# A change to a kernel

A Trainium2 kernel in raw Bass. Each change is traced through the code before it is run; then its result is given, and at the end why.

## The inputs

From the reference program:

~~~python
kernel_name = 'mk_hybrid_d2_jaxref_r8_6a40ac'
~~~

The reference program's inputs, by name, type and shape:

~~~text
L0_attn_a_x: float32 [1, 2048, 128]
L0_attn_a_W_r: float32 [128, 128]
L0_attn_a_W_k: float32 [128, 128]
L0_attn_a_W_v: float32 [128, 128]
L0_attn_a_W_w: float32 [128, 128]
L0_attn_a_W_o: float32 [128, 128]
L0_attn_a_u: float32 [16, 8]
L0_attn_a_tm_r: float32 [128]
L0_attn_a_tm_k: float32 [128]
L0_attn_a_tm_v: float32 [128]
L0_attn_a_tm_w: float32 [128]
L0_attn_a_ln_w: float32 [8]
L0_attn_a_ln_b: float32 [8]
L0_attn_b_W_qkv: float32 [384, 128]
L0_attn_b_W_out: float32 [128, 128]
L0_ffn_Wg: float32 [128, 8]
L0_ffn_bg: float32 [8]
L0_ffn_W1: float32 [8, 128, 256]
L0_ffn_b1: float32 [8, 256]
L0_ffn_W2: float32 [8, 256, 128]
L0_ffn_b2: float32 [8, 128]
L1_attn_a_W_q: float32 [128, 128]
L1_attn_a_W_k: float32 [128, 128]
L1_attn_a_W_v: float32 [128, 128]
L1_attn_a_b_q: float32 [128]
L1_attn_a_b_k: float32 [128]
L1_attn_a_b_v: float32 [128]
L1_attn_b_wq: float32 [128, 1024]
L1_attn_b_wk_down: float32 [128, 64]
L1_attn_b_wv_down: float32 [128, 64]
L1_attn_b_wk_up: float32 [32, 128]
L1_attn_b_wv_up: float32 [32, 128]
L1_attn_b_wo: float32 [1024, 128]
L1_ffn_W1: float32 [128, 512]
L1_ffn_b1: float32 [512]
L1_ffn_W2: float32 [512, 128]
L1_ffn_b2: float32 [128]
L1_ffn_ln_gamma: float32 [128]
L1_ffn_ln_beta: float32 [128]
L1_ffn_Wr: float32 [128, 8]
L1_ffn_br: float32 [8]
~~~

## The kernel

This version passes the check below. Parts that the changes do not touch are left out, as marked.

~~~python
from contextlib import ExitStack
import numpy as np
import concourse.bass as bass
from concourse import mybir
F32 = mybir.dt.float32
BF16 = mybir.dt.bfloat16
I32 = mybir.dt.int32
ALU = mybir.AluOpType
ACT = mybir.ActivationFunctionType
AX = mybir.AxisListType
RADD = bass.bass_isa.ReduceOp.add
P = 128
T = 2048
NT = T // P
CH = 512
NC = T // CH
TPC = CH // P
# ... lines 18 to 47 left out
class Kernel:
    def __init__(self, nc, ctx, dram):
# ... lines 50 to 53 left out
        self.H = sb("H", [P, NT, P])
        self.HT = sb("HT", [P, 1 + T])
# ... lines 56 to 64 left out
        self.ones_col = self.cst[:, 4 * P:4 * P + 32]
# ... lines 66 to 71 left out
        self.PS = ctx.enter_context(nc.psum_tensor("PS", [P, 8, CH], F32))
# ... lines 73 to 77 left out
    def bank(self, b, cols=CH):
        return self.PS[:, b, 0:cols]
N_CST = 5 + 8 + 2
class NormMemory:
    def __init__(self, k):
# ... lines 83 to 86 left out
        self.uses = 0
# ... lines 88 to 92 left out
        self.steps = k.sem("ln_steps")
# ... lines 94 to 101 left out
class CausalMemory:
    def __init__(self, k):
        self.first = [k.sem(f"first{b}") for b in range(2)]
        self.second = [k.sem(f"second{b}") for b in range(2)]
        self.stored_lo = k.sem("stored_lo")
        self.stored_hi = k.sem("stored_hi")
        self.filled = k.sem("filled")
        self.constants = k.sem("constants")
# ... lines 110 to 113 left out
        self.uses = self.constant_count = self.rest_count = self.rounded_count = 0
        self.first_count = self.second_count = 0
        self.lo_count = self.hi_count = 0
class RouterMemory:
    def __init__(self, k):
# ... lines 119 to 122 left out
        self.steps = k.sem("router_steps")
        self.uses = self.step_count = 0
        self.p = k.sb("rt_p", [P, NT, 8])
        self.a = k.sb("rt_a", [P, NT, 1])
        self.left = k.sb("rt_left", [P, NT, 8])
        self.sel = k.sb("rt_sel", [P, 2, NT, 8])
class LayerNorm(Stage):
    def __init__(self, k, src, dst, dst_t, src_ready, gamma=None, beta=None, banks=(0, 1, 2, 3)):
# ... lines 131 to 133 left out
        self.use = self.mem.uses
        self.mem.uses += 1
        self.ready = self.mem.ready
        self.ahead = 0
    def statistics(self, v, n, tiles):
        for i in range(tiles):
            v.bn_stats(self.mem.stats[:, bass.ds(n + i, 1), :], self.src[:, bass.ds(n + i, 1), :]) \
                .then_inc(self.mem.steps, 1)
# ... lines 142 to 146 left out
    def vector(self, v):
# ... lines 148 to 152 left out
        for n in range(NT):
            v.wait_ge(m.steps, first + n + 1)
# ... lines 155 to 157 left out
        v.reciprocal(m.rstd[:, :], m.sd[:, :]).then_inc(m.steps, 1)
        v.wait_ge(m.steps, first + NT + 1)
# ... lines 160 to 185 left out
class Setup(Stage):
    STEPS = 13
    def __init__(self, k):
# ... lines 189 to 195 left out
        self.steps = k.sem("setup_steps")
# ... lines 197 to 200 left out
        k.w0 = sb("w0", [P, 8, 256])
        k.w0b = sb("w0b", [P, 8, 2, P])
# ... lines 203 to 239 left out
    def loads(self):
        k, d = self.k, self.k.d
        out = []
        def load(dst, src):
            out.append((dst, src))
# ... lines 245 to 258 left out
        early, out = out, []
# ... lines 260 to 262 left out
        load(k.w0[:, :, :], d["L0_ffn_W1"].rearrange("e d h -> d e h"))
        for e in range(8):
            load(k.w0b[:, e, :, :], d["L0_ffn_W2"][e].rearrange("(m p) d -> p m d", p=P))
# ... lines 266 to 280 left out
        return early, out
    def sync(self, sp):
        sp.dma_start(self.k.X[:, :, :], self.k.d["L0_attn_a_x"][0].rearrange("(n p) d -> p n d", p=P)) \
            .then_inc(self.loaded_x, 16)
        early, rest = self.loads()
        for dst, src in early:
# ... lines 287 to 289 left out
    def gpsimd(self, g):
# ... lines 291 to 295 left out
        g.memset(k.HT[:, 0:1], 0.0).then_inc(self.zeroed, 1)
# ... lines 297 to 306 left out
    def copies(self, v):
        k, ch = self.k, Chain(v, self.steps)
# ... lines 309 to 327 left out
class LaterWeights(Stage):
# ... lines 329 to 349 left out
    def tensor(self, pe):
# ... lines 351 to 355 left out
        for ins_, _ in self.groups():
# ... lines 357 to 376 left out
    def scalar(self, act):
        k, s = self.k, self.setup
        n = 0
        for _, out in self.groups():
# ... lines 381 to 394 left out
    def vector(self, v):
        k, s, ch = self.k, self.setup, Chain(v, self.setup.steps, self.setup.STEPS)
# ... lines 397 to 413 left out
class Perturb:
    def __init__(self, k):
        self.k = k
        sb = k.sb
        self.steps = k.sem("perturb_steps")
# ... lines 419 to 424 left out
        self.below = sb("pbelow", [P, 2, 2, CH])
# ... lines 426 to 437 left out
    def gpsimd(self, g):
        k = self.k
        ch = Chain(g, self.steps)
# ... lines 441 to 449 left out
        for out, src in ((self.a[:, 0, :], k.w1[:, 0, :]), (self.a[:, 1, :], w2), (self.ab[:, :], k.b1[:, 0, :]),
                         (self.ac[:, :], k.b1col[:, 0:1])):
            low = self.below[:, 0, 0, 0:src.shape[-1]]
# ... lines 453 to 455 left out
        g.sem_clear(self.steps)
        with g.Fori(0, 31):
            ch = Chain(g, self.steps)
# ... lines 459 to 461 left out
            for s in range(2):
                for w in range(2):
                    ch.mark(g.tensor_scalar(self.below[:, w, s, :], self.a[:, w, :], tr[:, 2 * w + s:2 * w + s + 1],
# ... lines 465 to 467 left out
            bl = self.below[:, :, :, :].rearrange("p w s n -> p (w s) n")
# ... lines 469 to 480 left out
            g.sem_clear(self.steps)
        ch = Chain(g, self.steps)
        th = self.found[:, :].bitcast(F32)
        for i, (a, src, out) in enumerate(((self.a[:, 0, :], k.w1[:, 0, :], k.w1[:, 1, :]),
# ... lines 485 to 488 left out
            low = self.below[:, 0, 0, 0:w]
            top = self.below[:, 0, 1, 0:w]
            one = self.below[:, 1, 0, 0:w]
# ... lines 492 to 508 left out
class PerturbedRows(Stage):
    def __init__(self, perturb):
        self.perturb = perturb
    def gpsimd(self, g):
        self.perturb.gpsimd(g)
        g.wait_ge(self.perturb.ready, 16)
    def vector(self, v):
        self.perturb.split_b2(v)
class Rwkv(Stage):
    STEPS0, STEPS = 4, 7
    tiles_ahead = NT - TPC
    def __init__(self, k, ht, ln):
# ... lines 521 to 543 left out
        self.steps = s("steps")
# ... lines 545 to 561 left out
    def vector(self, v):
# ... lines 563 to 633 left out
        turn(0, Chain(v, self.steps), False)
        with v.Fori(1, NC) as c:
            turn(c, Chain(v, self.steps, c * self.STEPS + self.STEPS0 - self.STEPS), True)
        ch = Chain(v, self.steps, (NC - 1) * self.STEPS + self.STEPS0)
# ... lines 638 to 734 left out
class Experts(Stage):
# ... lines 736 to 750 left out
    def tensor(self, pe):
        k, E, M = self.k, self.E, self.M
        uses = E * M // 4
# ... lines 754 to 759 left out
        def turn(c, first):
            x = self.ht[:, bass.ds(1 + c * CH, CH)]
            def hidden(e):
                for m in range(M):
                    b, n = (e * M + m) % 4, (e * M + m) // 4
                    pe.wait_ge(self.hid_used[b], self.hid0 + c * uses + n)
                    pe.matmul(k.bank(b), self.w1(e, m), x, start=True, stop=True).then_inc(self.hid[b], 1)
            def output(e):
# ... lines 768 to 772 left out
                for m in range(M):
                    q, n = (e * M + m) % 4, (e * M + m) // 4
                    pe.wait_ge(self.hid_used[q], self.hid0 + c * uses + n + 1)
# ... lines 776 to 791 left out
    def scalar(self, s):
        k, E, M = self.k, self.E, self.M
        uses = E * M // 4
        for sem, val in self.needs:
            s.wait_ge(sem, val)
        def turn(c):
            for e in range(E):
                s.wait_ge(self.out[e % 2], self.out0 + c * (E // 2) + e // 2)
                for m in range(M):
                    b, n = (e * M + m) % 4, (e * M + m) // 4
                    s.wait_ge(self.hid[b], self.hid0 + c * uses + n + 1)
# ... lines 803 to 835 left out
class Router(Stage):
    def __init__(self, k, name, ht, ln, w, bias, top2):
        self.k, self.ht, self.ln, self.w, self.bias, self.top2 = k, ht, ln, w, bias, top2
        m = k.router_mem
        self.logits, self.shifted, self.exps, self.steps, self.read = m.logits, m.shifted, m.exps, m.steps, m.read
        self.nth, self.step0 = m.uses + 1, m.step_count
        m.uses += 1
# ... lines 843 to 856 left out
    def vector(self, v):
        k, m, ch = self.k, self.k.router_mem, Chain(v, self.steps, self.step0)
# ... lines 859 to 876 left out
        order = k.cst[:, CST_ORDER:CST_ORDER + 8].rearrange("p (a e) -> p a e", a=1).broadcast_to(full)
        ch(v.tensor_copy(m.left[:, :, :], m.p[:, :, :]))
        for r in range(2):
            sel = m.sel[:, r, :, :]
            ch(v.tensor_reduce(m.a[:, :, :], m.left[:, :, :], AX.X, ALU.max))
            ch(v.tensor_tensor(sel, m.left[:, :, :], col(m.a[:, :, :]), ALU.is_equal))
            ch(v.tensor_tensor(sel, sel, order, ALU.mult))
            ch(v.tensor_reduce(m.a[:, :, :], sel, AX.X, ALU.max))
            ch(v.tensor_tensor(sel, sel, col(m.a[:, :, :]), ALU.is_equal))
            if r == 0:
                ch(v.scalar_tensor_tensor(m.left[:, :, :], sel, -2.0, m.left[:, :, :], ALU.mult, ALU.add))
# ... lines 888 to 894 left out
class CausalHeads(Stage):
# ... lines 896 to 898 left out
    def __init__(self, k, name, ln, quads, sources, blocks, rows, kheads, value_w, vheads, vdim, scale, wout,
                 scratch, rotate, summed, rate, order, early, homes=None):
        self.k, self.name, self.ln, self.NQ = k, name, ln, quads
        self.sources, self.blocks, self.rows, self.kheads = sources, blocks, rows, kheads
        self.value_w, self.vheads, self.vdim, self.scale = value_w, vheads, vdim, scale
        self.wout, self.scratch, self.rotate, self.summed = wout, scratch, rotate, summed
        self.rate = rate
        self.order, self.early, self.homes = order, early, homes
        self.index = dict((gc, n) for n, gc in enumerate(order))
        self.NP = 1 + max(b[0] for b in blocks[0])
        s = lambda n: k.sem(name + "_" + n)
# ... lines 910 to 913 left out
        self.steps = s("steps")
        m, ns = k.causal_mem, len(sources)
        self.filled, self.constants = m.filled, m.constants
        self.first, self.second, self.stored_lo, self.stored_hi = m.first, m.second, m.stored_lo, m.stored_hi
        self.vproj, self.values, self.rests, self.rounded = m.vproj, m.values, m.rests, m.rounded
        self.use, self.constants0 = m.uses, m.constant_count
        self.first0, self.second0 = m.first_count, m.second_count
        self.lo0, self.hi0 = m.lo_count, m.hi_count
        m.first_count += 16 * self.loads_of([0]) * early // 2
        m.second_count += 16 * self.loads_of(range(1, self.NP)) * early // 2
# ... lines 924 to 926 left out
        m.uses += 1
        self.n_constants = NC * (2 if rotate else 1)
        m.constant_count += self.n_constants
        m.rest_count += NC * ns * (2 if rotate else 1)
        m.rounded_count += NC * ns * 2
        self.stacked = [s(f"stacked{b}") for b in range(2)]
        if summed:
            self.added = [s("added_g"), s("added_v")]
        else:
            self.sums_in = s("sums_in")
            self.inverted = s("inverted")
            self.sums_out = s("sums_out")
        self.ring_full = [s(f"ring_full{b}") for b in range(self.R)]
        self.ring_free = [s(f"ring_free{b}") for b in range(self.R)]
        self.maxima = s("maxima")
        self.max_rows = [s(f"max_rows{b}") for b in range(2)]
        self.scores = [s(f"scores{p}") for p in range(2)]
        self.exps = [s(f"exps{p}") for p in range(2)]
        self.weighted = s("weighted")
        self.moved = s("moved")
        self.normed = s("normed")
        self.ready = s("ready")
        self.starts = [0]
        for _, c in order:
            self.starts.append(self.starts[-1] + (c + 1) * TPC)
        self.total = self.starts[-1]
        self.plan = self.make_plan()
    def alloc(self, ctx):
        sb = lambda n, sh, dt=F32: self.k.sb(self.name + "_" + n, sh, dt, ctx)
        self.Q = sb("Q", [P, 2, 4, self.NP, T], BF16)
# ... lines 957 to 963 stand in the diff
        self.negT = sb("negT", [3 * 4 * TPC, 2, P], BF16)
        self.O = sb("O", [P, 2, CH])
        self.On = sb("On", [P, 2, CH])
        self.rec = sb("rec", [P, CH])
        self.sums = None if self.summed else sb("sums", [P, 4 * CH // P])
# ... lines 969 to 979 stand in the diff
                self.y = self.k.sb(self.name + "_y", [P, CH], F32, c)
                self.tab = self.k.sb(self.name + "_tab", [P, 2, T], F32, c)
    def chunk_maxima(self, g, c):
        items = []
        for i in range(TPC):
            for kc in range(c + 1):
                share = 1 if kc < c else TPC // (i + 1)
                items += [("max", g, c, i, kc, tuple(range(j, j + share))) for j in range(0, 4, share)]
        return items
    def make_plan(self):
        total = self.total
        items, due = [], []
        for n, (g, c) in enumerate(self.order):
            items += self.chunk_maxima(g, c)
            due.append((self.starts[n], len(items)))
        def wanted(u):
            late = max(min(d, np.ceil(d - self.rate * max(0, first - self.AHEAD - u))) for first, d in due)
            steady = (due[-1][1] - start) * u / (due[-1][0] - self.AHEAD)
            return int(min(len(items), max(late, start + steady)))
        start = 0
        start = wanted(0)
        steps = [[] for _ in range(total + 7)]
        turn_at = dict((d, self.order[i]) for i, (u, d) in enumerate(due))
        up_front, pending = [], []
        done = 0
# ... lines 1005 to 1024 stand in the diff
                steps[end + 6].append(("sum", g, c))
                steps[end + 7].append(("out", g, c))
        plan = [(None, it) for it in up_front]
        for u, mine in enumerate(steps):
            a, b = (len(mine) + 3) // 4, (len(mine) + 1) // 2
            ring = lambda part: [(None, it) for it in part]
            if u < total:
                plan.append((u, "scores0"))
            plan += ring(mine[:a])
            if u < total:
                plan.append((u, "scores1"))
            plan += ring(mine[a:b])
            if 1 <= u <= total:
                plan.append((u - 1, "weighted"))
            plan += [(u, relay[1:]) for relay in relays if relay[0] == u]
            plan += ring(mine[b:])
        return plan
    def ring_bank(self, ring):
        return ring % self.R, ring // self.R
    def unit(self, u):
        n = max(i for i in range(len(self.order)) if self.starts[i] <= u)
        g, c = self.order[n]
        kj = u - self.starts[n]
        q0 = max(0, kj - c * TPC) * P
        return g, c, kj, q0
    def chunk(self, g, c):
        return self.index[g, c]
    def tensor(self, pe):
        k, ns = self.k, len(self.sources)
        pe.wait_ge(self.ln.ready, self.ln.all_ready)
        for c in range(NC):
            for i, (w, partner) in enumerate(self.sources):
                if c:
                    pe.wait_ge(self.rests, self.rests0 + (c - 1) * ns * (2 if self.rotate else 1) + i + 1)
                h = k.HT[:, 1 + c * CH:1 + (c + 1) * CH]
# ... lines 1060 to 1064 left out
            if c == 0:
                pe.wait_ge(self.filled, self.use + 1)
                for n in range(NT):
                    at = n % TPC * P
                    ins = pe.matmul(k.PS[:, 4 + n // TPC, at:at + self.value_w.shape[-1]],
                                    k.HT[:, 1 + n * P:1 + (n + 1) * P], self.value_w, start=True, stop=True)
# ... lines 1071 to 1074 left out
        for u, item in self.plan:
# ... lines 1076 to 1079 left out
            elif item == "weighted":
                self.pe_weighted(pe, u)
            elif u is None:
                b, uses = self.ring_bank(ring)
                pe.wait_ge(self.ring_free[b], uses)
                self.pe_item(pe, item, 5 + b).then_inc(self.ring_full[b], 1)
                ring += 1
    def pe_item(self, pe, item, bank):
        k, kind = self.k, item[0]
        if kind == "max":
            _, g, c, i, kc, heads = item
            n = self.chunk(g, c)
            if n < self.early:
                pe.wait_ge(self.first[n % 2], self.first_done(n))
            else:
                pe.wait_ge(self.stacked[g % 2], 16 * self.stack_dmas * ((g + 1) // 2))
            w = CH if kc < c else (i + 1) * P
            q0 = c * CH + i * P
            for x, j in enumerate(heads):
                at = x * w
                ins = pe.matmul(k.PS[:, bank, at:at + w], self.Q[0:self.rows, g % 2, j, 0, q0:q0 + P],
                                self.K[0:self.rows, g % 2, j % self.kheads, 0, kc * CH:kc * CH + w],
                                start=True, stop=kc < c)
                if kc == c:
                    ins = pe.matmul(k.PS[:, bank, at + w - P:at + w], k.identb[:, :], k.mask_qk[:, :],
                                    start=False, stop=True)
            return ins
        if kind == "turn":
            _, g, c = item
            n = self.chunk(g, c)
            pe.wait_ge(self.maxima, n + 1)
            return pe.transpose(k.PS[:, bank, :].bitcast(BF16)[0:3 * 4 * TPC, 0:P],
                                self.negp[:, n % 2, :, :, :].rearrange("p j r i -> p (j r i)"), k.identb[:, :])
        if kind == "sum":
            _, g, c = item
            n = self.chunk(g, c)
            if self.summed:
# ... lines 1117 to 1123 stand in the diff
            return pe.matmul(k.bank(bank), k.den_rope, self.O[:, n % 2, :], start=True, stop=True)
        _, g, c = item
        n = self.chunk(g, c)
        pe.wait_ge(self.normed, n + 1)
        for i in range(TPC):
            ins = pe.matmul(k.PS[:, bank, i * P:(i + 1) * P], self.On[:, n % 2, i * P:(i + 1) * P],
                            self.wout[:, g, :], start=True, stop=True)
        return ins
    def first_unit(self, n):
        return self.starts[n]
    def pe_scores(self, pe, u, p):
        k = self.k
        g, c, kj, q0 = self.unit(u)
        n = self.chunk(g, c)
        if p == 0 and kj == 0:
            pe.wait_ge(self.max_rows[n % 2], 16 * 4 * (n // 2 + 1))
            if n < self.early and self.NP > 1:
                pe.wait_ge(self.second[n % 2], self.second_done(n))
        if u == 0:
            pe.wait_ge(self.split, NC * len(self.sources))
        pe.wait_ge(self.exps[p], u)
        for j in (2 * p, 2 * p + 1):
            diag = kj >= c * TPC
            for m in range(self.NP):
                r = self.rows + (3 if m == 0 else 0)
                ins = pe.matmul(k.PS[:, j, q0:CH], self.K[0:r, g % 2, j % self.kheads, m, kj * P:(kj + 1) * P],
                                self.Q[0:r, g % 2, j, m, c * CH + q0:(c + 1) * CH],
                                start=(m == 0), stop=(m == self.NP - 1 and not diag))
            if diag:
                ins = pe.matmul(k.PS[:, j, q0:q0 + P], k.identb[:, :], k.mask_kq[:, :], start=False, stop=True)
        ins.then_inc(self.scores[p], 1)
    def pe_weighted(self, pe, u):
        k = self.k
        g, c, kj, q0 = self.unit(u)
        n = self.chunk(g, c)
        last = (c + 1) * TPC - 1
        if kj == 0:
            if n > 0:
                pe.wait_ge(self.moved, n)
        for p in range(2):
# ... lines 1164 to 1170 stand in the diff
        k, v = self.k, self.vdim
        ns = len(self.sources)
        passes = 2 if self.rotate else 1
        self.write_constants(s, 0)
        for c in range(NC):
            if c >= 2:
                s.wait_ge(self.stored_lo, self.lo_done(c - 2))
                s.wait_ge(self.stored_hi, self.hi_done(c - 2))
            for i in range(ns):
                if self.rotate:
                    s.wait_ge(self.rests, self.rests0 + 2 * c * ns + i + 1)
                else:
                    s.wait_ge(self.projected, c * ns + i + 1)
                s.activation(self.parts[:, c % 2, i, 0, :], self.source(i), ACT.Copy).then_inc(self.rounded, 1)
            for i in range(ns):
                s.wait_ge(self.rests, self.rests0 + (c + 1) * passes * ns - ns + i + 1)
                s.activation(self.parts[:, c % 2, i, 1, :], self.x[:, i, :], ACT.Copy).then_inc(self.rounded, 1)
            if c + 1 < NC:
                self.write_constants(s, c + 1)
            s.wait_ge(self.filled, self.use + 1)
            s.wait_ge(self.vproj, self.use * NC + c + 1)
            s.activation(self.V[:, c * TPC:(c + 1) * TPC, :, 0:v],
                         k.PS[:, 4 + c, :].rearrange("p (n d) -> p n d", n=TPC)[:, :, 0:self.vheads * v]
                         .rearrange("p n (h d) -> p n h d", h=self.vheads), ACT.Copy).then_inc(self.values, 1)
        self.max_row_dmas(s, *self.order[0])
        total = self.total
# ... lines 1197 to 1211 stand in the diff
                    n = self.chunk(g, c)
                    s.wait_ge(self.weighted, u)
                    if n >= 2:
                        s.wait_ge(self.normed, n - 1)
                    s.activation(self.O[:, n % 2, :], k.bank(4), ACT.Copy).then_inc(self.moved, 1)
    def write_constants(self, s, c):
        k, cols = self.k, slice(c * CH, (c + 1) * CH)
        if self.rotate:
            zeros = k.zerosb[:, :].bitcast(F32)[64:self.rows, None, None, 0:1]
            s.activation(self.Q[64:self.rows, :, :, 0, cols].bitcast(F32),
                         zeros.broadcast_to([self.rows - 64, 2, 4, CH // 2]), ACT.Copy).then_inc(self.constants, 1)
        ones = k.onesb[:, :].bitcast(F32)[:, None, None, 0:1]
        s.activation(self.K[:, :, :, 0, cols].bitcast(F32), ones.broadcast_to([P, 2, self.kheads, CH // 2]),
                     ACT.Copy).then_inc(self.constants, 1)
    def gpsimd(self, g):
        if not self.summed:
            return
        for u in range(self.total):
            self.add_weights(g, u, 0, slice(0, 3))
# ... lines 1231 to 1244 stand in the diff
            eng.tensor_tensor(acc, acc, new, ALU.add).then_inc(self.added[who], 1)
    def source_bank(self, i):
        return 2 * i if self.rotate else i
    def source(self, i):
        return self.x[:, i, :] if self.rotate else self.k.bank(self.source_bank(i))
    def vector(self, v):
        k, ch, ns = self.k, Chain(v, self.steps), len(self.sources)
        if not self.summed:
            v.memset(self.V[:, :, :, self.vdim:self.vdim + 1], 1.0)
        v.wait_ge(self.ln.ready, self.ln.all_ready)
        v.memset(k.PS[:, 4, :], 0.0).then_inc(self.filled, 1)
        if self.rotate:
            v.wait_ge(self.table, 16)
        made, n = self.rests0, 0
        for c in range(NC):
            if self.rotate:
                for i in range(ns):
                    v.wait_ge(self.projected, c * ns + i + 1)
                    cols, b = slice(c * CH, (c + 1) * CH), self.source_bank(i)
                    if c:
                        v.wait_ge(self.split, (c - 1) * ns + i + 1)
                    ch.mark(v.tensor_tensor(self.x[:, i, :], k.bank(b), self.tab[:, 0, cols], ALU.mult))
                    ch(v.tensor_tensor(self.y[:, :], k.bank(b + 1), self.tab[:, 1, cols], ALU.mult))
                    v.tensor_tensor(self.x[:, i, :], self.x[:, i, :], self.y[:, :], ALU.add).then_inc(self.rests, 1)
                    made += 1
                    v.wait_ge(self.rests, made)
            for i in range(ns):
# ... lines 1272 to 1276 left out
                made += 1
            for i in range(ns):
                v.wait_ge(self.rests, made - ns + i + 1)
                v.wait_ge(self.rounded, self.rounded0 + (2 * c + 1) * ns + i + 1)
                if c >= 2 and i == 0:
                    v.wait_ge(self.stored_hi, self.hi_done(c - 2))
# ... lines 1283 to 1285 left out
        for u, item in self.plan:
            if u is not None:
                if item == "weighted" and self.summed:
                    self.add_weights(v, u, 1, slice(3, 4))
# ... lines 1290 to 1296 left out
            b, uses = self.ring_bank(ring)
            v.wait_ge(self.ring_full[b], uses + 1)
            self.dve_item(v, ch, item, 5 + b, ring)
            ring += 1
    def turned_at(self, g, c):
        return self.ring_items().index(("turn", g, c))
    def ring_items(self):
        return [it for u, it in self.plan if u is None]
    def dve_item(self, v, ch, item, bank, ring):
        k, kind = self.k, item[0]
        b, uses = self.ring_bank(ring)
        free = self.ring_free[b]
        if kind == "max":
            _, g, c, i, kc, heads = item
            n = self.chunk(g, c)
            w = CH if kc < c else (i + 1) * P
            v.tensor_reduce(self.mp[:, n % 2, kc, heads[0]:heads[-1] + 1, i],
                            k.PS[:, bank, 0:len(heads) * w].rearrange("p (h k) -> p h k", h=len(heads)), AX.X, ALU.max) \
                .then_inc(free, 1)
            if (i, kc, heads[-1]) == (TPC - 1, c, 3):
                neg, part = self.neg[:, n % 2, :, :], self.negp[:, n % 2, :, :, :]
                for back in range(self.R):
                    if ring >= back:
                        b, uses = self.ring_bank(ring - back)
                        v.wait_ge(self.ring_free[b], uses + 1)
# ... lines 1322 to 1329 left out
        elif kind == "turn":
            _, g, c = item
# ... lines 1332 to 1335 left out
        elif kind == "sum":
            _, g, c = item
            n = self.chunk(g, c)
            if self.summed:
                if n:
                    v.wait_ge(self.normed, n)
                v.wait_ge(self.moved, n + 1)
                v.reciprocal(self.rec[:, :], k.bank(bank)).then_inc(free, 1)
                v.wait_ge(free, uses + 1)
                v.tensor_tensor(self.On[:, n % 2, :], self.O[:, n % 2, :], self.rec[:, :], ALU.mult) \
                    .then_inc(self.normed, 1)
            else:
                ch(v.tensor_tensor(self.On[:, n % 2, :], self.O[:, n % 2, :], k.bank(bank), ALU.mult))
                v.sem_inc(self.normed, 1)
                v.sem_inc(free, 1)
        else:
            _, g, c = item
            xc = k.X[:, c * TPC:(c + 1) * TPC, :]
            v.tensor_tensor(xc, xc, k.bank(bank).rearrange("p (n d) -> p n d", n=TPC), ALU.add).then_inc(free, 1)
            if g == self.NQ - 1:
                v.wait_ge(free, uses + 1)
                v.sem_inc(self.ready, 1)
                if c < NC - 1 and self.next_ln:
                    self.next_ln.statistics(v, c * TPC, TPC)
    def x_ready(self, c):
        return [(self.ready, c + 1)]
    def parts_of(self, m, row, first, parts):
# ... lines 1363 to 1375 stand in the diff
                    else:
                        rows = self.scratch[src, first, :, cols].rearrange("(h r) t -> h r t", r=d)[h:h + heads]
                    sp.dma_start(operand[row:row + parts * d, g % 2, 0:heads, m, cols],
                                 rows.rearrange("h r t -> r h t")).then_inc(done, 16)
    def loads_of(self, planes):
        return sum(1 for b in self.blocks[0] + self.blocks[1] for m, _, _, _ in self.parts_of(*b) if m in planes)
    def q_source(self, g):
        return (0, 4 * g) if self.rotate else (g, 0)
    def k_source(self, g):
        return (1, 4 * g) if self.rotate else (2, g)
    @property
    def heads(self):
        return self.scratch.shape[1] if self.rotate else 4
    @property
    def stack_dmas(self):
        return self.loads_of(range(self.NP))
    def store_parts(self, sp, c):
        ns, cols = len(self.sources), slice(c * CH, (c + 1) * CH)
        if c:
            sp.wait_ge(self.stored_lo, self.lo_done(c - 1))
            sp.wait_ge(self.stored_hi, self.hi_done(c - 1))
        for i in range(ns):
            sp.wait_ge(self.rounded, self.rounded0 + (2 * c + 1) * ns + i + 1)
            if self.rotate:
                for part in range(2):
                    sp.dma_start(self.scratch[i, :, part * 8:(part + 1) * 8, cols],
                                 self.parts[:, c % 2, i, part, :]).then_inc(self.stored_lo, 16)
            else:
                sp.dma_start(self.scratch[i, 0:2, :, cols].rearrange("q p t -> p q t"),
                             self.parts[:, c % 2, i, 0:2, :]).then_inc(self.stored_lo, 16)
        for i in range(ns):
            sp.wait_ge(self.split, c * ns + i + 1)
            out = self.scratch[i, :, 16:24, cols] if self.rotate else self.scratch[i, 2, :, cols]
            sp.dma_start(out, self.parts[:, c % 2, i, 2, :]).then_inc(self.stored_hi, 16)
    def load_early(self, sp, n):
        g, c = self.order[n]
        cols = slice(c * CH, (c + 1) * CH)
        sp.wait_ge(self.constants, self.constants0 + (c + 1) * self.n_constants // NC)
        sp.wait_ge(self.stored_lo, self.lo_done(c))
        if self.rotate:
            sp.wait_ge(self.stored_hi, self.hi_done(c))
        if n >= 2:
            sp.wait_ge(self.first[n % 2], self.first_done(n - 2))
        self.load_stacks(sp, g, cols, [0], self.first[n % 2])
        if self.NP > 1:
            sp.wait_ge(self.stored_hi, self.hi_done(c))
            if n >= 2:
                sp.wait_ge(self.second[n % 2], self.second_done(n - 2))
            self.load_stacks(sp, g, cols, range(1, self.NP), self.second[n % 2])
    def first_done(self, n):
        return self.first0 + 16 * self.loads_of([0]) * (n // 2 + 1)
    def second_done(self, n):
        return self.second0 + 16 * self.loads_of(range(1, self.NP)) * (n // 2 + 1)
    def lo_done(self, c):
        return self.lo0 + 16 * len(self.sources) * (2 if self.rotate else 1) * (c + 1)
    def hi_done(self, c):
        return self.hi0 + 16 * len(self.sources) * (c + 1)
    def max_row_dmas(self, eng, g, c):
        n = self.chunk(g, c)
        b, uses = self.ring_bank(self.turned_at(g, c))
        eng.wait_ge(self.ring_free[b], uses + 1)
        for j in range(4):
            eng.dma_start(self.Q[self.rows:self.rows + 3, g % 2, j, 0, c * CH:(c + 1) * CH],
                          self.negT[3 * TPC * j:3 * TPC * (j + 1), n % 2, :]).then_inc(self.max_rows[n % 2], 16)
    def sync(self, sp):
        sp.wait_ge(self.ln.mem.moments, self.ln.use + 1)
        if self.rotate:
            sp.dma_start(self.tab[:, :, :], self.k.d["rotation"]).then_inc(self.table, 16)
        loaded = 0
        for c in range(NC):
            self.store_parts(sp, c)
            if loaded < min(self.early, NC):
                self.load_early(sp, loaded)
                loaded += 1
        while loaded < min(self.early, NC):
            self.load_early(sp, loaded)
            loaded += 1
        for u, item in self.plan:
            if item[0] == "turn":
                _, g, c = item
                n = self.chunk(g, c)
                if n:
                    self.max_row_dmas(sp, g, c)
# ... lines 1459 to 1468 stand in the diff
                if item[0] == "sums":
                    sp.wait_ge(self.moved, n + 1)
                    sp.dma_start(self.sums[:, :], rows).then_inc(self.sums_in, 16)
                else:
                    sp.wait_ge(self.inverted, n + 1)
                    sp.dma_start(rows, self.rec[:, 0:4 * CH // P]).then_inc(self.sums_out, 16)
class FullHead(Stage):
    tiles_ahead = NT - 1
    def __init__(self, k, name, ln):
        self.k, self.name, self.ln = k, name, ln
        s = lambda n: k.sem(name + "_" + n)
        self.projected = s("projected")
        self.q_ready = s("q_ready")
        self.k_ready = s("k_ready")
        self.vproj = s("vproj")
        self.values = s("values")
        self.tile = s("tile")
        self.scores = s("scores")
        self.maxima = s("maxima")
        self.exps = s("exps")
        self.turned = s("turned")
        self.moved = s("moved")
        self.weighted = s("weighted")
        self.added = s("added")
        self.steps = s("steps")
        self.scale = float(P ** -0.5)
    def alloc(self, ctx):
        sb = lambda n, sh, dt=F32: self.k.sb(self.name + "_" + n, sh, dt, ctx)
        self.qT = sb("qT", [P, T])
        self.kT = sb("kT", [P, T])
        self.v = sb("v", [P, NT, P])
        self.qi = sb("qi", [P, 2, P])
        self.pr = sb("pr", [P, 2, T])
        self.pT = sb("pT", [P, NT, P])
        self.neg = sb("neg", [P, 2])
        self.sum = sb("sum", [P, 2])
        self.rec = sb("rec", [P, 2])
    def tensor(self, pe):
        k = self.k
        pe.wait_ge(self.ln.ready, self.ln.all_ready)
        def turn(c):
            pe.wait_ge(self.q_ready, c)
            pe.wait_ge(self.k_ready, c)
            for i in range(2):
                ins = pe.matmul(k.bank(i), k.w3[:, i, :], k.HT[:, bass.ds(1 + c * CH, CH)], start=True, stop=True)
            ins.then_inc(self.projected, 1)
        each(pe, NC, turn)
        for c in range(NC):
            if c >= 2:
                pe.wait_ge(self.values, c - 1)
            for i in range(TPC):
                n = c * TPC + i
                ins = pe.matmul(k.PS[:, 4 + c % 2, i * P:(i + 1) * P], k.HT[:, 1 + n * P:1 + (n + 1) * P],
# ... lines 1522 to 1532 left out
        def weigh(i, b):
# ... lines 1534 to 1549 left out
            ins.then_inc(self.weighted, 1)
# ... lines 1551 to 1560 left out
    def scalar(self, s):
# ... lines 1562 to 1570 left out
        def exps(i, b):
            s.wait_ge(self.maxima, i + 1)
            s.activation(self.pr[:, b, :], k.PS[:, 0:NC, :].rearrange("p c n -> p (c n)"), ACT.Exp,
                         bias=self.neg[:, b:b + 1], scale=self.scale, accum_out=self.sum[:, b:b + 1]) \
                .then_inc(self.exps, 1)
        def move(i, b):
            for q in range(NC):
                s.wait_ge(self.turned, i * NC + q + 1)
                if q == 0:
                    s.wait_ge(self.weighted, i)
# ... lines 1581 to 1597 left out
    def vector(self, v):
# ... lines 1599 to 1610 left out
        def maxima(i, b, first=0):
            v.wait_ge(self.scores, i + 1)
            v.tensor_reduce(self.neg[:, b:b + 1], k.PS[:, 0:NC, :].rearrange("p c n -> p (c n)"), AX.X, ALU.max,
                            negate=True).then_inc(self.steps, 1)
            v.wait_ge(self.steps, first + 2 * i)
            v.tensor_scalar(self.neg[:, b:b + 1], self.neg[:, b:b + 1], self.scale, None, ALU.mult) \
                .then_inc(self.maxima, 1)
        def add(i, b, later=True):
            if later and self.next_ln:
                v.wait_ge(self.added, i)
                self.next_ln.statistics(v, i - 1, 1)
            v.wait_ge(self.weighted, i + 1)
            v.reciprocal(self.rec[:, b:b + 1], self.sum[:, b:b + 1]).then_inc(self.steps, 1)
            v.wait_ge(self.steps, 2 * i + 3)
            xi = k.X[:, bass.ds(i, 1), :].rearrange("p a d -> p (a d)")
            v.scalar_tensor_tensor(xi, k.PS[:, 6 + b, 0:P], self.rec[:, b:b + 1], xi, ALU.mult, ALU.add) \
                .then_inc(self.added, 1)
# ... lines 1628 to 1639 left out
        if self.next_ln:
            v.wait_ge(self.added, i)
            self.next_ln.statistics(v, i - 1, 1)
        v.wait_ge(self.weighted, i + 1)
        v.reciprocal(self.rec[:, 1:2], self.sum[:, 1:2]).then_inc(self.steps, 1)
        v.wait_ge(self.steps, 2 * NT)
        v.scalar_tensor_tensor(k.X[:, i, :], k.PS[:, 7, 0:P], self.rec[:, 1:2], k.X[:, i, :], ALU.mult, ALU.add) \
            .then_inc(self.added, 1)
    def x_ready(self, c):
        return [(self.added, (c + 1) * TPC)]
CST_ORDER = N_CST * P
CST_COLS = N_CST * P + 8
def constants():
# ... lines 1653 to 1666 left out
def rotation():
    freqs = (np.float32(1.0) / np.float32(10000.0) ** (np.arange(0, 8, 2, dtype=np.float32) / np.float32(8))) \
        .astype(np.float32)
    ang = np.outer(freqs, np.arange(T, dtype=np.float32)).astype(np.float32)
# ... lines 1671 to 1681 left out
def build(nc, d, upto=8, start=0):
    with ExitStack() as ctx:
        k = Kernel(nc, ctx, d)
        k.setup = Setup(k)
        perturb = Perturb(k)
        stages = []
        x_ready = lambda c: [(k.setup.loaded_x, 16)]
        def norm():
            ln = LayerNorm(k, k.X, k.H, k.HT, x_ready)
# ... lines 1691 to 1694 left out
            stages.append(ln)
            return ln
        def experts0(name):
            ln = norm()
            r = Router(k, name + "_router", ln.dst_t, ln, k.wg[:, :], k.bg, True)
            e = Experts(k, name, ln.dst_t, ln, r, lambda e, m: k.w0[:, e, m * P:(m + 1) * P],
                        lambda e, m: k.w0b[:, e, m, :], lambda e, m: k.b0[:, e, m:m + 1], k.seed0, ACT.Gelu, 8, 2)
# ... lines 1702 to 1705 left out
        def rope_attention():
# ... lines 1707 to 1715 left out
            stages.append(a)
            return a.x_ready
        def rwkv():
            stages.append(k.setup)
# ... lines 1720 to 1730 left out
        def full_attention():
# ... lines 1732 to 1735 left out
            stages.append(a)
            return a.x_ready
        def experts1(name, first):
            with ExitStack() as arena:
                ln = norm()
                h2 = k.sb(name + "_h2", [P, NT, P], F32, arena)
                h2t = k.sb(name + "_h2t", [P, 1 + T], F32, arena)
                if first:
                    stages.append(PerturbedRows(perturb))
                inner = LayerNorm(k, k.H, h2, h2t, lambda c: [(k.ln_mem.normed, ln.chunk_ready(c))],
                                  gamma=k.vec[:, 9:10], beta=k.vec[:, 10:11], banks=(6, 7, 6, 7))
                r = Router(k, name + "_router", h2t, inner, k.wr[:, :], k.br, False)
                e = Experts(k, name, k.HT, ln, r, lambda e, m: k.w1[:, e, m * P:(m + 1) * P],
                            lambda e, m: k.w1b[:, e, m, :], lambda e, m: k.b1[:, e, m:m + 1], k.seed1,
                            ACT.Gelu_apprx_tanh, 2, 4, needs=[(perturb.rows_split, 8), (perturb.ready, 16)],
                            between=[inner, r])
                e.alloc(arena)
            stages.append(e)
            return e.x_ready
        def latent_attention():
            ln = norm()
            qb = [(0, 0, 0, 2), (0, 64, 0, 1), (1, 0, 0, 3)]
            kb = [(0, 0, 0, 1), (0, 32, 0, 2), (1, 0, 2, 1), (1, 32, 1, 1), (1, 64, 0, 1)]
            sources = [(k.wc[:, 4 * g:4 * g + 4, :].rearrange("p h l -> p (h l)"), None) for g in range(2)]
# ... lines 1760 to 1768 stand in the diff
            return a.x_ready
        makers = [rwkv, lambda: experts0("moe1"), rope_attention, lambda: experts0("moe2"), full_attention,
                  lambda: experts1("ffn1", True), latent_attention, lambda: experts1("ffn2", int(start) == 7)]
        for make in makers[start:int(upto)]:
            x_ready = make()
        stored = k.sem("stored")
        block = ctx.enter_context(nc.Block())
        out = d["out"][0].rearrange("(n p) d -> p n d", p=P)
        @block.sync
        def _(sp):
            for s in stages:
                s.sync(sp)
            for c in range(NC):
                for sem, val in x_ready(c):
                    sp.wait_ge(sem, val)
                sp.dma_start(out[:, c * TPC:(c + 1) * TPC, :], k.X[:, c * TPC:(c + 1) * TPC, :]) \
                    .then_inc(stored, 16)
            sp.wait_ge(stored, 16 * NC)
        @block.gpsimd
        def _(g):
            for s in stages:
                s.gpsimd(g)
        @block.tensor
        def _(pe):
# ... lines 1793 to 1795 left out
        def _(act):
# ... lines 1797 to 1799 left out
        def _(v):
            for s in stages:
                s.vector(v)
def scratch(nc, d):
    d["b2_scratch"] = nc.dram_tensor("b2_scratch", (2 * P,), F32).ap()
    d["rope_parts"] = nc.dram_tensor("rope_parts", (2, 16, 3 * 8, T), BF16).ap()
    d["latent_parts"] = nc.dram_tensor("latent_parts", (3, 3, P, T), BF16).ap()
def kernel(**inputs):
# ... lines 1808 to 1811 left out
    arrays["in_const"] = constants()
    arrays["in_rotation"] = rotation()
    d = {n[3:]: nc.dram_tensor(n, a.shape, F32, kind="ExternalInput").ap() for n, a in arrays.items()}
    d["out"] = nc.dram_tensor("out", (1, T, P), F32, kind="ExternalOutput").ap()
# ... lines 1816 to 1819 left out
~~~

## The check

Each version is built for the chip and then run in the instruction-level simulator with its race detector on. The run must end, and the outputs must be finite and agree with the reference within bounds. A version can fail by a data race, a semaphore race, a deadlock, NaN or inf, wrong values, a read of memory that it has not written, or a refusal by the build. The simulator fills memory that was never written with NaN and refuses most reads of bytes that still belong to an earlier tile. The race detector takes semaphore waits and drains, with what follows from them, as order. Queue order serves between TensorE's matmuls and transposes, except in the row-tile case below; on another engine it does not order a compute instruction's write after an earlier compute instruction's read, whatever the distance. It also counts as data races, when nothing orders them, two engines on one PSUM bank and 32-partition quadrant, reads included; two matmuls from different row tiles of one tiling mode into one bank and quadrant; and two Pool instructions in which different Q7 cores both read or both write the same 16 partitions, the cores being counted from each operand's start partition. A wait on an engine's compute instruction covers its earlier compute instructions. Most reads of SBUF or PSUM bytes last written under another tensor's name are refused, padding included.

## Change 1, to the kernel above

~~~diff
--- before.py
+++ after.py
@@ -957,7 +957,7 @@
         self.K = sb("K", [P, 2, self.kheads, self.NP, T], BF16)
         self.vcols = self.vdim + (0 if self.summed else 1)
         self.V = sb("V", [P, NT, self.vheads, self.vcols])
-        self.acc = self.homes[2] if self.summed else None
+        self.acc = self.homes[1] if self.homes else None
         self.mp = sb("mp", [P, 2, NC, 4, TPC])
         self.neg = sb("neg", [P, 2, 4, TPC])
         self.negp = sb("negp", [P, 2, 4, 3, TPC], BF16)
@@ -969,11 +969,13 @@
         ns = len(self.sources)
         self.parts = sb("parts", [P, 2, ns, 3, CH], BF16)
         if self.homes:
-            self.PT = self.homes[0:2]
+            self.PT = self.homes[0]
+            self.B = len(self.PT)
         else:
             with ExitStack() as c:
                 pt = self.k.sb(self.name + "_PT", [P, 2, 4, CH], F32, c)
                 self.PT = [pt[:, b, :, :] for b in range(2)]
+                self.B = 2
         with ExitStack() as c:
             self.x = self.k.sb(self.name + "_x", [P, ns, CH], F32, c)
             if self.rotate:
@@ -1005,20 +1007,20 @@
         for u in range(-1, total):
             mine = steps[u] if u >= 0 else up_front
             for i in range(max(2, wanted(u + 1) - done)):
-                if pending and (i > pending[0][0] or done == len(items)):
+                if pending and i >= pending[0][0]:
                     mine.append(("turn",) + pending.pop(0)[1])
                 if done < wanted(u + 1):
                     mine.append(items[done])
                     done += 1
                     if done in turn_at:
-                        pending.append((i + 2, turn_at[done]))
-            pending = [(0, at) for _, at in pending]
+                        pending.append((total, turn_at[done]))
+            pending = [(min(1, left), at) for left, at in pending]
         relays = []
         for n, (g, c) in enumerate(self.order):
             end = self.starts[n + 1] - 1
             if self.summed:
                 steps[end + 2].append(("sum", g, c))
-                steps[end + 3].append(("out", g, c))
+                steps[end + 4].append(("out", g, c))
             else:
                 relays.append((end + 2, "sums", g, c))
                 relays.append((end + 4, "reciprocals", g, c))
@@ -1117,7 +1119,7 @@
                 pe.wait_ge(self.added[0], self.first_unit(n + 1))
                 pe.wait_ge(self.added[1], self.first_unit(n + 1))
                 for j in range(4):
-                    ins = pe.matmul(k.PS[32 * j:32 * j + 32, bank, :], k.ones_col, self.acc[:, j, :],
+                    ins = pe.matmul(k.PS[32 * j:32 * j + 32, bank, :], k.ones_col, self.acc[n % 2][:, j, :],
                                     start=True, stop=True)
                 return ins
             pe.wait_ge(self.sums_out, 16 * (n + 1))
@@ -1164,7 +1166,7 @@
             pe.wait_ge(self.exps[p], u + 1)
         for j in range(4):
             v = self.V[:, kj, (4 * g + j) if self.vheads > 4 else g, :]
-            ins = pe.matmul(k.PS[32 * j:32 * j + self.vcols, 4, q0:CH], v, self.PT[u % 2][:, j, q0:CH],
+            ins = pe.matmul(k.PS[32 * j:32 * j + self.vcols, 4, q0:CH], v, self.PT[u % self.B][:, j, q0:CH],
                             start=(kj == 0), stop=(kj == last))
         ins.then_inc(self.weighted, 1)
     def scalar(self, s):
@@ -1197,15 +1199,16 @@
         for u in range(total + 1):
             if u < total:
                 _, _, _, q0 = self.unit(u)
-                if u >= 2:
-                    s.wait_ge(self.weighted, u - 1)
+                if u >= self.B:
+                    s.wait_ge(self.weighted, u - self.B + 1)
                     if self.summed:
-                        s.wait_ge(self.added[0], u - 1)
-                        s.wait_ge(self.added[1], u - 1)
+                        s.wait_ge(self.added[0], u - self.B + 1)
+                        s.wait_ge(self.added[1], u - self.B + 1)
                 for p in range(2):
                     s.wait_ge(self.scores[p], u + 1)
-                    s.activation(self.PT[u % 2][:, 2 * p:2 * p + 2, q0:CH], k.PS[:, 2 * p:2 * p + 2, q0:CH],
+                    s.activation(self.PT[u % self.B][:, 2 * p:2 * p + 2, q0:CH], k.PS[:, 2 * p:2 * p + 2, q0:CH],
                                  ACT.Exp, scale=self.scale).then_inc(self.exps[p], 1)
+                self.load_quad(s, u)
             if u:
                 g, c, kj, _ = self.unit(u - 1)
                 if kj == (c + 1) * TPC - 1:
@@ -1231,14 +1234,14 @@
     def add_weights(self, eng, u, who, heads):
         quad, c, kj, q0 = self.unit(u)
         n = self.chunk(quad, c)
-        if kj == 0 and n:
-            b, uses = self.ring_bank(self.ring_items().index(("sum",) + self.order[n - 1]))
+        if kj == 0 and n >= 2:
+            b, uses = self.ring_bank(self.ring_items().index(("sum",) + self.order[n - 2]))
             eng.wait_ge(self.ring_full[b], uses + 1)
         if u:
             eng.wait_ge(self.added[who], u)
         for p in range(who, 2):
             eng.wait_ge(self.exps[p], u + 1)
-        new, acc = self.PT[u % 2][:, heads, q0:CH], self.acc[:, heads, q0:CH]
+        new, acc = self.PT[u % self.B][:, heads, q0:CH], self.acc[n % 2][:, heads, q0:CH]
         if kj == 0:
             eng.tensor_copy(acc, new).then_inc(self.added[who], 1)
         else:
@@ -1363,13 +1366,27 @@
         if self.rotate:
             return [(m, row, first, parts)]
         return [(m, row + 32 * p, first + p, 1) for p in range(parts)]
-    def load_stacks(self, sp, g, cols, planes, done):
-        d = P // self.heads
+    def load_quad(self, s, u):
+        g, c, kj, _ = self.unit(u)
+        if self.early == len(self.order) or g + 1 == self.NQ or c != 1:
+            return
+        if kj == 0:
+            if g:
+                s.wait_ge(self.weighted, self.starts[self.index[g, 0]])
+            else:
+                s.wait_ge(self.constants, self.constants0 + self.n_constants)
+                s.wait_ge(self.stored_lo, self.lo_done(NC - 1))
+                s.wait_ge(self.stored_hi, self.hi_done(NC - 1))
+        if kj < self.stack_dmas:
+            self.load_stacks(s, g + 1, slice(0, T), range(self.NP), self.stacked[(g + 1) % 2], [kj])
+    def load_stacks(self, sp, g, cols, planes, done, only=None):
+        d, made = P // self.heads, 0
         for operand, heads, (src, h), blocks in ((self.Q, 4, self.q_source(g), self.blocks[0]),
                                                  (self.K, self.kheads, self.k_source(g), self.blocks[1])):
             for block in blocks:
                 for m, row, first, parts in self.parts_of(*block):
-                    if m not in planes:
+                    made += 1
+                    if m not in planes or (only and made - 1 not in only):
                         continue
                     if self.rotate:
                         rows = self.scratch[src, h:h + heads, first * d:(first + parts) * d, cols]
@@ -1459,10 +1476,6 @@
                     if loaded < self.early:
                         self.load_early(sp, loaded)
                         loaded += 1
-                if c == 1 and self.early < len(self.order) and g + 1 < self.NQ:
-                    if g:
-                        sp.wait_ge(self.weighted, self.starts[self.index[g, 0]])
-                    self.load_stacks(sp, g + 1, slice(0, T), range(self.NP), self.stacked[(g + 1) % 2])
             elif item[0] in ("sums", "reciprocals"):
                 n = self.chunk(*item[1:])
                 rows = self.O[self.vdim::32, n % 2, :]
@@ -1760,9 +1773,11 @@
             a = CausalHeads(k, "latent", ln, 2, sources + [(k.wkv[:, :, :].rearrange("p a l -> p (a l)"), None)], (qb, kb), 96, 1,
                             k.wkv[:, 1, :], 2, 32, float(P ** -0.5), k.wy, d["latent_parts"], False, True, 4.5,
                             [(g, c) for c in range(NC) for g in range(2)], 2 * NC,
-                            homes=[k.w0[:, :, :].rearrange("p (j e) h -> p j (e h)", j=4),
-                                   k.w0b[:, :, :, :].rearrange("p (j e) m d -> p j (e m d)", j=4),
-                                   perturb.below[:, :, :, :].rearrange("p w s n -> p (w s) n")])
+                            homes=[[k.w0[:, :, :].rearrange("p (j e) h -> p j (e h)", j=4),
+                                    k.w0b[:, :, :, :].rearrange("p (j e) m d -> p j (e m d)", j=4),
+                                    k.HT[:, 1:1 + T].rearrange("p (j t) -> p j t", j=4)],
+                                   [perturb.below[:, :, :, :].rearrange("p w s n -> p (w s) n"),
+                                    k.H[:, :, :].rearrange("p (j n) d -> p j (n d)", j=4)]])
             with ExitStack() as arena:
                 a.alloc(arena)
             stages.append(a)
~~~

### Trace

1. The diff in order.
 - Hunk 1: `self.acc` becomes `homes[1]`, a list of two buffers, or None.
 - Hunk 2: `self.PT` becomes `homes[0]` (three buffers), with `self.B` as its length; B = 2 without homes.
 - Hunk 3: `make_plan` changes when "turn" items leave `pending`, and "out" moves from end+3 to end+4.
 - Hunks 4 and 5: PE "sum" reads `acc[n % 2]`, and `pe_weighted` reads `PT[u % self.B]`.
 - Hunk 6: scalar waits and exp writes use B, and `load_quad` is added on the scalar queue.
 - Hunk 7: `add_weights` waits for the sum of n-2, and indexes PT and acc.
 - Hunks 8 and 9: `load_quad` is added, `load_stacks` gains `only`, and the sync loads are removed.
 - Hunk 10: latent homes add `k.HT[:, 1:1+T]` (PT) and `k.H` (acc).

2. Are the new views legal? w0 is [128,8,256], giving j=4 rows of 512. w0b is [128,8,2,128], giving 4 × 512. H is [128,16,128], giving 4 × 512. HT's slice of 2048 gives 4 × 512 and starts 4 bytes in, a multiple of the fp32 element size. All are SBUF, written by ScalarE, VectorE or Pool and read by TensorE. Column 0 of HT, zeroed in setup, lies outside the view. Legal.

3. Could the exp write HT while projections still read it? HT is PT[2], first written at u=2 after `s.wait_ge(self.scores[p], u + 1)`, which is 3. The scores matmuls follow every `k.HT` projection and value matmul in `tensor`, and a wait on an engine's compute instruction covers its earlier compute instructions. Ordered.

4. Is reuse in B slots safe? At u=3 the scalar waits weighted, added[0] and added[1] ≥ 1, so unit 0's three readers are done. At u=79 it waits for 77, so unit 76 is done, the last holder of slot 79 % 3 = 1 (76 % 3 = 1). For rope B = 2 gives the old u-1. Closed.

5. Is acc safe? Chunk 0 uses `below`, chunk 1 uses H, and chunk 2 returns to `below` after `ring_full` of sum 0. That sum sits at step starts[1]+1 = 5, while `add_weights` for starts[2] = 8 comes at step 9, so the vector plan has passed it. The last sum waits both `added` at total. The next norm's statistics for the last chunk follow `ready`, which follows out, normed and that sum. H is therefore drained before the statistics that feed a new H. "out" at total+3 fits `total + 7` steps, and On of chunk n is rewritten only at sum n+2, later on PE. Closed.

6. Is `load_quad` sound? In latent, `early` = 8 = len(order), so it returns at once. In rope it issues pieces during c == 1, at units kj = 0, 1, and so on, with `only=[kj]`, whose list is truthy also for [0]. For g = 0 it waits for the stores and constants; for g > 0 it waits for weighted at the start of chunk (g, 0). The rope blocks are in left-out lines, so the piece count cannot be tested against kj < 8.

7. Where does the turn of the first chunk land? A chunk has 16c + 11 max items: 11, 27, 43, 59. At u = -1, `mine` is `up_front`. With due[0] = (0, 11), `first - AHEAD - u` is not positive for u = 0 and any non-negative AHEAD, so wanted(0) ≥ 11 and the eleven items of `order[0]` go up front. At i = 10, done = 11 is in `turn_at`.
 - Old: `pending.append((i + 2, ...))` gave 12, and `i > 12` emitted it at i = 13, still up front if wanted(0) ≥ 14.
 - New: `pending.append((total, turn_at[done]))`, emitted only if `i >= pending[0][0]`, that is i ≥ total.
 After the pass, `min(1, left)` makes it 1. At u = 0, i = 1, the turn is appended to `steps[0]`, not to `up_front`.

8. Could up_front be long enough that i reaches total anyway? Rope comes first in `makers`. Its scratch has 16 heads, so four quads of 4 heads. With 40 units a quad, total is 160 and a quad has 140 items. Reaching i = 160 needs 161 items up front, hence items of a later quad when chunks run quad by quad. Such items past `early` wait on `stacked`, whose loads now issue inside the scalar unit loop, after unit 0. So a list that long would itself stall. The rate, order and AHEAD of rope are left out, but a short lead is the only one that the two-slot `mp` and `negp` suggest. For latent, total = 80, and wanted(0) would need above 80 of 280 items: with rate 4.5 that takes AHEAD near 16 units. The turn leaves the up-front list for every plausible value.

9. Does the plan then issue that turn before it is needed? For u = 0 the plan is built as
 - `plan.append((u, "scores0"))`,
 - then `plan += ring(mine[:a])`, `scores1`, and further ring pieces.
 So the turn in `steps[0]`, at index 1 or so, follows (0, "scores0"). PE walks the plan in order. At `pe_scores(pe, 0, 0)`, p == 0 and kj == 0, it meets `pe.wait_ge(self.max_rows[n % 2], 16 * 4 * (n // 2 + 1))`, i.e. max_rows[0] ≥ 64.

10. Who raises max_rows[0]? Only `max_row_dmas`, four DMAs of 16. For `order[0]` the scalar calls `self.max_row_dmas(s, *self.order[0])` before its unit loop, and sync skips it by `if n:`. That call starts with `eng.wait_ge(self.ring_free[b], uses + 1)` for `self.turned_at(g, c)`, the ring use of the turn. Ring use of the turn is freed only by `dve_item` after `ring_full`, which only `pe_item(...).then_inc(self.ring_full[b], 1)` for that turn raises. That instruction stands behind PE's blocked wait.

11. Can any other increment break the cycle? max_rows[0] also serves n = 2, from the sync queue, but that needs its own turn, later still in PE's plan. Earlier uses of bank 5 + b free it at most `uses` times, one short of `uses + 1`. So PE waits for the DMAs, the scalar waits for the vector's free, the vector waits for ring_full, and PE holds that. The cycle closes at u = 0 of rope attention, and in the same way in latent.

12. Weighing: the buffer moves of steps 2 to 5 close, with HT as PT[2] the riskiest access and `scores` its order. The first turn placed behind the first scores is schedule-independent and comes before any unit finishes, so before any `load_quad` or exp write. The forecast is a hang in the first attention stage, unless the unseen AHEAD were extraordinarily large.

Verdict before the run: it deadlocks (chance of passing: 6 in 100).

### Result

The version deadlocked.

~~~text
DeadlockException: Deadlock detected!
simulate(): machine quiescent with 17 timeline(s) still parked — deadlock:
  core 0 I-10204: parked on SemWait { wait: SyncWait { sync_type: semaphore, id: 193, ant_name: Some("rope_ring_free0"), wait_mode: sem_ge_imm, wait_value: Some(20), wait_reg: None }, receive_overhead_ns: 4 }
  core 0 I-13347: parked on SemWait { wait: SyncWait { sync_type: semaphore, id: 192, ant_name: Some("rope_ring_full2"), wait_mode: sem_ge_imm, wait_value: Some(19), wait_reg: None }, receive_overhead_ns: 7 }
  core 0 I-1960: parked on SemWait { wait: SyncWait { sync_type: semaphore, id: 197, ant_name: Some("rope_max_rows0"), wait_mode: sem_ge_imm, wait_value: Some(64), wait_reg: None }, receive_overhead_ns: 12 }
[cut]
~~~

## Trying a fix

Steps 7, 9 and 10 found it. In the cut message, rope_max_rows0 at 64 is PE's wait before unit 0, rope_ring_free0 at 20 the scalar's for the first turn, and rope_ring_full2 at 19 the vector's. Turns completed in the up-front pass need an up-front place.

~~~diff
--- before.py
+++ after.py
@@ -1014,5 +1014,5 @@
                     done += 1
                     if done in turn_at:
-                        pending.append((total, turn_at[done]))
+                        pending.append((i + 3 if u < 0 else total, turn_at[done]))
             pending = [(min(1, left), at) for left, at in pending]
         relays = []
~~~

At u = -1 the first turn is due at i = 13, the place that `i > 12` gave it before, so it precedes scores0 of unit 0. Later turns keep the deferral to the next step, where at least two iterations exist. The remaining risks are the quad loads, whose piece count for rope is unseen, and the three PT and two acc buffers, which the hang hid. Their printed waits close, so a pass is likely. Chance of passing: 85 in 100.

The patched version passed the check.

The run confirms that `i + 3` for `u < 0` cures the cycle; the patched version was not run on a chip. Deferral is given up for every turn appended up front, while later ones keep it. The cause overstates with "need an up-front place": only the turn of `order[0]` must precede the first scores. The fix rests on at least 14 iterations in the up-front pass, a length set by the left-out AHEAD. The kernel before the change passed with its first turn released at the same i = 13, and no diff touches `wanted`, so both stages reach it. Latent passed too, but no hunk was tested alone.

## Why change 1 failed

The rule is the code's: the engine's queue is in order, and a semaphore wait must not stand ahead of work on that queue which its increment needs. Before the change, `i > pending[0][0]` with `i + 2` released the first turn inside the up-front list, and `(0, at)` acted only on turns left over after a pass. A chip would hang too; the Trainium skill's page "Debugging Trainium Hangs" lists an unsatisfiable set of semaphore waits as a cause.

The trace in hindsight. The forecast was right, and steps 7, 9 and 10 decided it. Step 8 says that rope comes first in `makers`, but `rwkv` and `experts0("moe1")` stand before it. Rope is only the first of the two printed `CausalHeads` stages, and the forecast does not rest on the slip.

Step 8 also rested on the left-out AHEAD and a guess of a short lead. The message settles it for rope: with three ring banks, which its values fit, 19 · 3 + 0 = 57 is the first turn and 18 · 3 + 2 = 56 the item before it. So 56 items, numbered from 0, ran up front, below the total of 160. The same stall in latent, claimed in step 11, was never run.

Step 6 left the piece count of `load_quad` open. The patched version keeps that code and the buffer moves of steps 2 to 5, and the check accepts them together.

To carry over. When a change delays an item in a statically built issue plan, recompute where the first one lands, and check that no wait ahead of it on the same in-order queue needs its result.
